# Layer 3 edge rows: six dense rows per half instead of five, with the masks, the gap scratch and the transpose banks rearranged to make room

A Trainium2 kernel in raw Bass, reviewed for correctness before it was run.

## The reference

~~~python
import numpy as np
import jax
import jax.numpy as jnp
def _softmax(x, axis=-1):
    return jax.nn.softmax(x, axis=axis)
def _gelu(x):
    return jax.nn.gelu(x, approximate=True)
def _silu(x):
    return jax.nn.silu(x)
def _sigmoid(x):
    return jax.nn.sigmoid(x)
def _layernorm(x, axis=-1, eps=1e-05):
    m = jnp.mean(x, axis=axis, keepdims=True)
    v = jnp.var(x, axis=axis, keepdims=True)
    return (x - m) / jnp.sqrt(v + eps)
def _scatter_add(tgt, idx, src, axis=0):
    return tgt.at[idx].add(src)
def _segment_sum(src, seg, n):
    return jax.ops.segment_sum(src, seg, n)
kernel_name = 'mk_gnn_preln_d4_gnn_r8_92187a'
def setup_inputs(seed: int=0):
    np.random.seed(seed)
    _w = jnp.asarray
    def _rec_inputs():
        import jax
        import jax.numpy as jnp
        _gk = jax.random.key(seed)
        x = -0.000202 + 1 * jax.random.normal(jax.random.fold_in(_gk, 1), (6250, 64), jnp.float32)
        _s = jax.random.randint(jax.random.fold_in(_gk, 2), (100000,), 0, 6250, jnp.int32)
        _d = jax.random.randint(jax.random.fold_in(_gk, 3), (100000,), 0, 6250, jnp.int32)
        _loop = jnp.arange(6250, dtype=jnp.int32)
        src = jnp.concatenate([_s, _d, _loop])
        dst = jnp.concatenate([_d, _s, _loop])
        _o = jnp.argsort(dst, stable=True)
        src = src[_o]
        dst = dst[_o]
        edge_attr_48 = 5.93493e-05 + 1.00006 * jax.random.normal(jax.random.fold_in(_gk, 12), (206250, 48), jnp.float32)
        edge_type_3 = jax.random.randint(jax.random.fold_in(_gk, 14), (206250,), 0, 3, jnp.int32)
        return (x, src, dst, edge_attr_48, edge_type_3)
    x, src, dst, edge_attr_48, edge_type_3 = _rec_inputs()
    def _L0_gnn_setup():
        import jax, jax.numpy as jnp
        import numpy as np
        N_NODES = 12500
        N_EDGES = 200000
        NODE_IN = 64
        EDGE_OUT = 48
        HIDDEN = 256
        NODE_OUT = 64
        def scatter_mean(src, index, dim_size):
            s = jax.ops.segment_sum(src, index, num_segments=dim_size)
            cnt = jax.ops.segment_sum(jnp.ones((src.shape[0],), src.dtype), index, num_segments=dim_size)
            return s / jnp.maximum(cnt, 1.0)[:, None]
        key = jax.random.key(seed)
        ks = jax.random.split(key, 8)
        x = jax.random.normal(ks[0], (N_NODES, NODE_IN), dtype=jnp.float32)
        edge_index = jax.random.randint(ks[1], (2, N_EDGES), 0, N_NODES, dtype=jnp.int64)
        edge_attr = jax.random.normal(ks[2], (N_EDGES, EDGE_OUT), dtype=jnp.float32)
        u = jax.random.normal(ks[3], (1, 16), dtype=jnp.float32)
        batch = jnp.zeros((N_NODES,), dtype=jnp.int64)
        fan1 = NODE_IN + EDGE_OUT
        W1 = jax.random.uniform(ks[4], (fan1, HIDDEN), minval=-1.0, maxval=1.0) / np.sqrt(fan1)
        b1 = jax.random.uniform(ks[5], (HIDDEN,), minval=-1.0, maxval=1.0) / np.sqrt(fan1)
        W2 = jax.random.uniform(ks[6], (HIDDEN, NODE_OUT), minval=-1.0, maxval=1.0) / np.sqrt(HIDDEN)
        b2 = jax.random.uniform(ks[7], (NODE_OUT,), minval=-1.0, maxval=1.0) / np.sqrt(HIDDEN)
        return {'x': x, 'edge_index': edge_index, 'edge_attr': edge_attr, 'u': u, 'batch': batch, 'W1': W1, 'b1': b1, 'W2': W2, 'b2': b2}
    _L0_gnn_all = _L0_gnn_setup()
    _L0_gnn_in = {k: v for k, v in _L0_gnn_all.items() if k in ('u', 'W1', 'b1', 'W2', 'b2')}
    del _L0_gnn_all
    def _L1_gnn_setup():
        import jax, jax.numpy as jnp
        import numpy as np
        N_NODES = 12500
        key = jax.random.key(seed)
        k1, k2, k3 = jax.random.split(key, 3)
        x = jax.random.normal(k1, (N_NODES, 64), dtype=jnp.float32)
        edge_index = jax.random.randint(k2, (2, 156250), 0, N_NODES, dtype=jnp.int64)
        W = jax.random.normal(k3, (128, 64), dtype=jnp.float32) * (1.0 / np.sqrt(128.0))
        b = jnp.zeros((64,), dtype=jnp.float32)
        return {'x': x, 'edge_index': edge_index, 'W': W, 'b': b}
    _L1_gnn_all = _L1_gnn_setup()
    _L1_gnn_in = {k: v for k, v in _L1_gnn_all.items() if k in ('W', 'b')}
    del _L1_gnn_all
    def _L2_gnn_setup():
        import jax, jax.numpy as jnp
        import numpy as np
        N, E, D, H = (6250, 62500, 64, 8)
        LN_EPS = 1e-05
        SM_EPS = 1e-16
        SLOPE = 0.2
        def layer_norm(x, g, b):
            mu = jnp.mean(x, axis=-1, keepdims=True)
            var = jnp.mean((x - mu) ** 2, axis=-1, keepdims=True)
            return (x - mu) * jax.lax.rsqrt(var + LN_EPS) * g + b
        key = jax.random.key(seed)
        ks = jax.random.split(key, 12)
        glorot = lambda k, shape: jax.random.normal(k, shape, jnp.float32) * np.sqrt(2.0 / (shape[0] + shape[-1]))
        return {'x': jax.random.normal(ks[0], (N, D), jnp.float32), 'edge_index': jax.random.randint(ks[1], (2, E), 0, N, jnp.int64), 'W_att': glorot(ks[2], (D, H * D)), 'att_src': glorot(ks[3], (H, D)), 'att_dst': glorot(ks[4], (H, D)), 'bias_att': jnp.zeros((D,), jnp.float32), 'W1': glorot(ks[5], (D, 2 * D)), 'b1': jnp.zeros((2 * D,), jnp.float32), 'W2': glorot(ks[6], (2 * D, D)), 'b2': jnp.zeros((D,), jnp.float32), 'ln1_g': jnp.ones((D,), jnp.float32), 'ln1_b': jnp.zeros((D,), jnp.float32), 'ln2_g': jnp.ones((D,), jnp.float32), 'ln2_b': jnp.zeros((D,), jnp.float32)}
    _L2_gnn_all = _L2_gnn_setup()
    _L2_gnn_in = {k: v for k, v in _L2_gnn_all.items() if k in ('W_att', 'att_src', 'att_dst', 'bias_att', 'W1', 'b1', 'W2', 'b2', 'ln1_g', 'ln1_b', 'ln2_g', 'ln2_b')}
    del _L2_gnn_all
    def _L3_gnn_setup():
        import jax, jax.numpy as jnp
        import numpy as np
        N_NODES = 12500
        N_EDGES = 125000
        IN_DIM = 64
        OUT_DIM = 64
        NUM_REL = 3
        key = jax.random.key(seed)
        ks = jax.random.split(key, 6)
        x = jax.random.normal(ks[0], (N_NODES, IN_DIM), dtype=jnp.float32)
        edge_index = jax.random.randint(ks[1], (2, N_EDGES), 0, N_NODES, dtype=jnp.int64)
        edge_type = jax.random.randint(ks[2], (N_EDGES,), 0, NUM_REL, dtype=jnp.int64)
        scale = 1.0 / np.sqrt(IN_DIM)
        W_rel = jax.random.uniform(ks[3], (NUM_REL, OUT_DIM, IN_DIM), dtype=jnp.float32, minval=-scale, maxval=scale)
        W_self = jax.random.uniform(ks[4], (OUT_DIM, IN_DIM), dtype=jnp.float32, minval=-scale, maxval=scale)
        b_self = jax.random.uniform(ks[5], (OUT_DIM,), dtype=jnp.float32, minval=-scale, maxval=scale)
        return {'x': x, 'edge_index': edge_index, 'edge_type': edge_type, 'W_rel': W_rel, 'W_self': W_self, 'b_self': b_self}
    _L3_gnn_all = _L3_gnn_setup()
    _L3_gnn_in = {k: v for k, v in _L3_gnn_all.items() if k in ('W_rel', 'W_self', 'b_self')}
    del _L3_gnn_all
    return {'x': x, 'src': src, 'dst': dst, 'edge_attr_48': edge_attr_48, 'edge_type_3': edge_type_3, 'L0_gnn_u': _L0_gnn_in['u'], 'L0_gnn_W1': _L0_gnn_in['W1'], 'L0_gnn_b1': _L0_gnn_in['b1'], 'L0_gnn_W2': _L0_gnn_in['W2'], 'L0_gnn_b2': _L0_gnn_in['b2'], 'L1_gnn_W': _L1_gnn_in['W'], 'L1_gnn_b': _L1_gnn_in['b'], 'L2_gnn_W_att': _L2_gnn_in['W_att'], 'L2_gnn_att_src': _L2_gnn_in['att_src'], 'L2_gnn_att_dst': _L2_gnn_in['att_dst'], 'L2_gnn_bias_att': _L2_gnn_in['bias_att'], 'L2_gnn_W1': _L2_gnn_in['W1'], 'L2_gnn_b1': _L2_gnn_in['b1'], 'L2_gnn_W2': _L2_gnn_in['W2'], 'L2_gnn_b2': _L2_gnn_in['b2'], 'L2_gnn_ln1_g': _L2_gnn_in['ln1_g'], 'L2_gnn_ln1_b': _L2_gnn_in['ln1_b'], 'L2_gnn_ln2_g': _L2_gnn_in['ln2_g'], 'L2_gnn_ln2_b': _L2_gnn_in['ln2_b'], 'L3_gnn_W_rel': _L3_gnn_in['W_rel'], 'L3_gnn_W_self': _L3_gnn_in['W_self'], 'L3_gnn_b_self': _L3_gnn_in['b_self']}
def reference(x, src, dst, edge_attr_48, edge_type_3, L0_gnn_u, L0_gnn_W1, L0_gnn_b1, L0_gnn_W2, L0_gnn_b2, L1_gnn_W, L1_gnn_b, L2_gnn_W_att, L2_gnn_att_src, L2_gnn_att_dst, L2_gnn_bias_att, L2_gnn_W1, L2_gnn_b1, L2_gnn_W2, L2_gnn_b2, L2_gnn_ln1_g, L2_gnn_ln1_b, L2_gnn_ln2_g, L2_gnn_ln2_b, L3_gnn_W_rel, L3_gnn_W_self, L3_gnn_b_self):
    import jax
    import jax.numpy as jnp
    def _L0_gnn_ref(x, edge_index, edge_attr, u, batch, W1, b1, W2, b2):
        import jax, jax.numpy as jnp
        import numpy as np
        N_NODES = 12500
        N_EDGES = 200000
        NODE_IN = 64
        EDGE_OUT = 48
        HIDDEN = 256
        NODE_OUT = 64
        def scatter_mean(src, index, dim_size):
            s = jax.ops.segment_sum(src, index, num_segments=dim_size)
            cnt = jax.ops.segment_sum(jnp.ones((src.shape[0],), src.dtype), index, num_segments=dim_size)
            return s / jnp.maximum(cnt, 1.0)[:, None]
        edge_attr_agg = scatter_mean(edge_attr, edge_index[0], x.shape[0])
        combined = jnp.concatenate([x, edge_attr_agg], axis=1)
        h = jax.nn.relu(combined @ W1 + b1)
        return h @ W2 + b2
    def _L1_gnn_ref(x, edge_index, W, b):
        import jax, jax.numpy as jnp
        import numpy as np
        N_NODES = 12500
        n = x.shape[0]
        row, col = (edge_index[0], edge_index[1])
        neigh = jax.ops.segment_sum(x[row], col, num_segments=n)
        count = jax.ops.segment_sum(jnp.ones_like(col, dtype=x.dtype), col, num_segments=n)
        count = jnp.where(count == 0, jnp.asarray(1.0, x.dtype), count)
        neigh = neigh / count[:, None]
        x_aggr = jnp.concatenate([x, neigh], axis=-1)
        out = x_aggr @ W + b
        return jax.nn.relu(out)
    def _L2_gnn_ref(x, edge_index, W_att, att_src, att_dst, bias_att, W1, b1, W2, b2, ln1_g, ln1_b, ln2_g, ln2_b):
        import jax, jax.numpy as jnp
        import numpy as np
        N, E, D, H = (6250, 62500, 64, 8)
        LN_EPS = 1e-05
        SM_EPS = 1e-16
        SLOPE = 0.2
        def layer_norm(x, g, b):
            mu = jnp.mean(x, axis=-1, keepdims=True)
            var = jnp.mean((x - mu) ** 2, axis=-1, keepdims=True)
            return (x - mu) * jax.lax.rsqrt(var + LN_EPS) * g + b
        n = x.shape[0]
        h = (x @ W_att).reshape(n, H, D)
        a_src = jnp.einsum('nhc,hc->nh', h, att_src)
        a_dst = jnp.einsum('nhc,hc->nh', h, att_dst)
        loops = jnp.arange(n, dtype=edge_index.dtype)
        src = jnp.concatenate([edge_index[0], loops])
        dst = jnp.concatenate([edge_index[1], loops])
        e = a_src[src] + a_dst[dst]
        e = jnp.where(e > 0, e, SLOPE * e)
        m = jax.ops.segment_max(e, dst, num_segments=n)
        e = jnp.exp(e - m[dst])
        s = jax.ops.segment_sum(e, dst, num_segments=n)
        alpha = e / (s[dst] + SM_EPS)
        msg = alpha[:, :, None] * h[src]
        out = jax.ops.segment_sum(msg, dst, num_segments=n)
        att_out = out.mean(axis=1) + bias_att
        x1 = layer_norm(att_out + x, ln1_g, ln1_b)
        ff = jax.nn.relu(x1 @ W1 + b1) @ W2 + b2
        return layer_norm(ff + x1, ln2_g, ln2_b)
    def _L3_gnn_ref(x, edge_index, edge_type, W_rel, W_self, b_self):
        import jax, jax.numpy as jnp
        import numpy as np
        N_NODES = 12500
        N_EDGES = 125000
        IN_DIM = 64
        OUT_DIM = 64
        NUM_REL = 3
        out = x @ W_self.T + b_self
        src = x[edge_index[0]]
        msg = jnp.zeros((src.shape[0], W_rel.shape[1]), dtype=x.dtype)
        for r in range(W_rel.shape[0]):
            msg = msg + jnp.where((edge_type == r)[:, None], src @ W_rel[r].T, 0.0)
        out = out.at[edge_index[1]].add(msg)
        return jax.nn.relu(out)
    edge_index = jnp.stack([src, dst])
    batch0 = jnp.zeros((6250,), jnp.int32)
    h = jnp.maximum(_layernorm(x, axis=-1), 0.0)
    x = x + _L0_gnn_ref(h, edge_index, edge_attr_48, L0_gnn_u, batch0, L0_gnn_W1, L0_gnn_b1, L0_gnn_W2, L0_gnn_b2)
    h = jnp.maximum(_layernorm(x, axis=-1), 0.0)
    x = x + _L1_gnn_ref(h, edge_index, L1_gnn_W, L1_gnn_b)
    h = jnp.maximum(_layernorm(x, axis=-1), 0.0)
    x = x + _L2_gnn_ref(h, edge_index, L2_gnn_W_att, L2_gnn_att_src, L2_gnn_att_dst, L2_gnn_bias_att, L2_gnn_W1, L2_gnn_b1, L2_gnn_W2, L2_gnn_b2, L2_gnn_ln1_g, L2_gnn_ln1_b, L2_gnn_ln2_g, L2_gnn_ln2_b)
    h = jnp.maximum(_layernorm(x, axis=-1), 0.0)
    x = x + _L3_gnn_ref(h, edge_index, edge_type_3, L3_gnn_W_rel, L3_gnn_W_self, L3_gnn_b_self)
    return x
_drawn_inputs = setup_inputs
def setup_inputs(seed=0):
    import zlib
    import numpy as np
    out = dict(_drawn_inputs(seed))
    spreads = {'L1_gnn_b': (0.0, 0.1),
     'L2_gnn_bias_att': (0.0, 0.1),
     'L2_gnn_b1': (0.0, 0.331),
     'L2_gnn_b2': (0.0, 0.1),
     'L2_gnn_ln1_g': (1.0, 0.2),
     'L2_gnn_ln1_b': (0.0, 0.1),
     'L2_gnn_ln2_g': (1.0, 0.2),
     'L2_gnn_ln2_b': (0.0, 0.1)}
    factors = {'edge_attr_48': 3.158,
     'L2_gnn_att_src': 8.0,
     'L2_gnn_att_dst': 8.0,
     'L3_gnn_b_self': 3.989}
    for name, (base, spread) in spreads.items():
        noise = np.random.default_rng([zlib.crc32(name.encode()), seed]).standard_normal(out[name].shape)
        drawn = base * np.exp(spread * noise) if base else spread * noise
        out[name] = jnp.asarray(drawn.astype(out[name].dtype))
    for name, factor in factors.items():
        out[name] = (out[name] * factor).astype(out[name].dtype)
    return out
~~~

## The kernel before

This version passed the check below.

Parts that the change does not touch are left out, as marked.

~~~python
import concourse.bass as bass
from concourse import mybir
from contextlib import ExitStack
f32, i32, bf16 = mybir.dt.float32, mybir.dt.int32, mybir.dt.bfloat16
ALU = mybir.AluOpType
ACT = mybir.ActivationFunctionType
X = mybir.AxisListType.X
P = 128
D = 64
FE = 48
HEADS = 8
HD = HEADS * D
HALF = 26
NACC = 4
JB = 7
BD = 16
GROUP = 4
QUAD = 8
RING = 6
TRING = 16
TSEMS = 4
SUMS0 = 2
GATES = 8
AHEAD = 6
SPLITS = 3
WORDS = SPLITS * HEADS // 2
ROW = D + 1 + WORDS
KEPT = D + 2
BIG = 1e30
BN = 4
HOTS = 4
GP = 12
HS = 18
NZ = HALF - HS
ZB = 10
LN_EPS = 1e-5
# ... lines 37 to 39 left out
class Chain:
    KINDS = ("c", "hw", "sw") + tuple(f"side{n}{t}" for n in range(4) for t in ("", "hw"))
    UNIT = {k: 1 if k == "c" or k[-1].isdigit() else 16 for k in KINDS}
# ... lines 43 to 45 left out
    def prepare(self):
        used = {s[2] for s in self.steps} | ({"c", "pace"} if self.loops else set())
        self.sem = {k: self.ctx.enter_context(self.nc.semaphore(f"{self.name}_{k}")) for k in sorted(used)}
# ... lines 49 to 61 left out
    def emit(self, engine, eng, i):
        total, count = self.total(), dict.fromkeys(self.KINDS, 0)
        count["c"] = 1 if self.loops else 0
        before = "c"
        for n_step, (e, fn, kind, n, join) in enumerate(self.steps):
            if e == engine:
                if count[before]:
                    eng.wait_ge(self.sem[before], i * total[before] + count[before])
                elif n_step and self.prev:
                    for c in self.prev:
# ... lines 72 to 75 left out
                for k in self.KINDS[3:]:
                    if count[k] and int(k[4]) in [int(n) for n in lanes]:
                        eng.wait_ge(self.sem[k], count[k])
                done = fn(eng, i)
                if done is None:
                    eng.sem_inc(self.sem[kind], n)
                else:
                    for d in done if isinstance(done, list) else [done]:
                        d.then_inc(self.sem[kind], self.UNIT[kind])
            count[kind] += self.UNIT[kind] * n
            if not kind.startswith("side"):
                before = kind
# ... lines 88 to 108 left out
def build(nc, x, src, dst, edge_attr, edge_type, w0a, b0a, w0b, b0b, w1, b1, watt, att_s, att_d, batt, wf1, bf1, wf2,
          bf2, g1, be1, g2, be2, w3, b3, out):
    N, E = x.shape[0], src.shape[0]
    T = -(-E // (P * 2 * HALF)) * 2 * HALF
    EP = P * T
    J = -(-(N + 1) // (P * JB)) * JB
    NP = P * J
    HI = NP // P
    TF = E // P
    REST = E - TF * P
    DUMP = NP
    TAILE = E - (P - 1) * T
    PN, TAILN = N // J, N - N // J * J
    NB = NP // BD
    NQ = -(-(EP // P + NB) // (QUAD * RING)) * RING
    KP = NQ * QUAD
    KW = -(-KP // P)
    TW = -(-T // P)
    TU = -(-T // QUAD)
    NG2 = -(-TU // P)
    BP = NB // 4
    NH = BD * HEADS
    KW4 = -(-(EP // P + NP // BN) // P)
    KP4 = KW4 * P
    HB = HI * BN
    HP = P // 2
    assert TF == T - 1 and 0 < REST < P and 0 < TAILE <= T and HI <= P and PN == P - 1 and 0 < TAILN < J
    def dram(name, shape, dt=f32):
        return nc.dram_tensor(name, shape, dt).ap()
# ... lines 138 to 161 left out
    with top:
        def sb(name, shape, dt=f32, ctx=top):
            return ctx.enter_context(nc.sbuf_tensor(name, shape, dt))
        def sem(name, into=None):
            if into is None:
                return top.enter_context(nc.semaphore(name))
            into.append(nc.alloc_semaphore(name))
# ... lines 169 to 172 left out
        banks = top.enter_context(nc.psum_tensor("banks", [P, 8, 512], f32))
# ... lines 174 to 194 left out
        def normalise(ch, dst_t, src_t, tmp, relu=True, gain=None, shift=None):
            full = [P, J, D]
            s3, q3 = st[:, :].unsqueeze(2), st2[:, :].unsqueeze(2)
            V = "vector"
# ... lines 199 to 265 left out
        prevf = sb("prev_f", [P, 1], f32, c0)
        def load_runs(e, tile, flat):
            body = flat[0:(P - 1) * T].rearrange("(p t) -> p t", t=T)
            d = [e.dma_start(tile[a:b, :], body[a:b, :]) for a, b in rows_of(P - 1)]
            return d + [e.dma_start(tile[P - 1:P, 0:TAILE], flat[(P - 1) * T:E].unsqueeze(0))]
        def node_rows(e, tile, flat, back=False):
            body = flat[0:PN * J, :].rearrange("(p j) f -> p j f", j=J)
            pairs = [(tile[a:b, :, :], body[a:b, :, :]) for a, b in rows_of(PN)]
            pairs.append((tile[PN:PN + 1, 0:TAILN, :], flat[PN * J:N, :].unsqueeze(0)))
            return [e.dma_start(b, a) if back else e.dma_start(a, b) for a, b in pairs]
        ch = chain("setup")
# ... lines 277 to 331 left out
        V = "vector"
# ... lines 333 to 348 left out
        GROUPS = [(r, min(r + 4, HS)) for r in range(0, HS, 4)]
        NG = len(GROUPS)
        assert NG % 2 and 2 * HS % NACC == 0
        W0 = FE + 1
        ZA = -(-J // ZB)
        ZW = [min(ZB, J - a * ZB) * W0 for a in range(ZA)]
        HAT = ps[ZA - 1][:, 448:448 + HI]
# ... lines 356 to 505 left out
        with ExitStack() as ctx:
# ... lines 507 to 515 left out
            ohhi = [sb(f"onehot_hi{h}", [P, HALF, HI], bf16, ctx) for h in range(2)]
            dig = [sb(f"src_digits{h}", [P, NZ, ZA + 1], f32, ctx) for h in range(2)]
            srow = [sb(f"src_rows{h}", [P, HS * P], f32, ctx) for h in range(2)]
            away = [sb(f"dst_digits_negated{n}", [P, HALF], f32, ctx) for n in range(2)]
            gap = [sb(f"digit_distance{n}", [P, 6, w], bf16, ctx) for n, w in enumerate((P, HI))]
            one = sb("one", [P, 1], f32, ctx)
            HOTG = [(k * HALF // NG, (k + 1) * HALF // NG) for k in range(NG)]
            assert max(b - a for a, b in HOTG) <= 6
            TT = -(-(T + HALF) // P)
            LOOPS = T // (2 * HALF)
            room = [part[:, :, :].rearrange("p j f -> p (j f)"), both[:, :, :].rearrange("p j f -> p (j f)")]
            taken = [0, 0]
            def borrow(k, n, dt=f32):
                w = n if dt == f32 or dt == i32 else (n + 1) // 2
                taken[k] += w
                v = room[k][:, taken[k] - w:taken[k]]
                return v if dt == f32 else v.bitcast(dt)[:, 0:n]
            spread0 = [[borrow(0, ZB * W0, bf16).rearrange("p (b f) -> p b f", f=W0) for n in range(SPLITS)] for k in range(2)]
            place0 = [borrow(0, ZA * P, bf16).rearrange("p (a c) -> p a c", c=P) for k in range(2)]
            left0 = [borrow(0, NZ * W0).rearrange("p (r f) -> p r f", f=W0) for n in range(2)]
            high0 = [borrow(1, NZ * W0, bf16).rearrange("p (r f) -> p r f", f=W0) for n in range(2)]
            HH = 2 * LOOPS
            digs = borrow(1, (HH + 1) * NZ * (ZA + 1))
            dig_v = digs[:, 0:HH * NZ * (ZA + 1)].rearrange("p (h r c) -> p h r c", r=NZ, c=ZA + 1)
            dig_i = borrow(1, HH * NZ, i32).rearrange("p (h r) -> p h r", r=NZ)
            dig_p, dig_j, dig_a = (borrow(1, HH * NZ).rearrange("p (h r) -> p h r", r=NZ) for n in range(3))
            src_z = src0f[:, 0:T].rearrange("p (h r) -> p h r", r=HALF)[:, :, HS:HALF]
            l0_sems = []
# ... lines 544 to 560 left out
            with nc.Block() as block:
# ... lines 562 to 659 left out
                def _(e):
# ... lines 661 to 706 left out
                    def spread(hh, h, m):
# ... lines 708 to 712 left out
                        e.tensor_tensor(place0[b], bc(ps[7][:, 0:P].unsqueeze(1), [P, ZA, P]),
                                        bc(dig[h][:, m, 0:ZA].unsqueeze(2), [P, ZA, P]), ALU.is_equal)
                        for n, t in enumerate((pack[h][:, HS + m, :], left0[0][:, m, :], left0[1][:, m, :])):
                            last = e.scalar_tensor_tensor(spread0[b][n], bc(ps[7][:, 0:ZB].unsqueeze(2), [P, ZB, W0]),
                                                          dig[h][:, m, ZA:ZA + 1], bc(t.unsqueeze(1), [P, ZB, W0]),
                                                          ALU.is_equal, ALU.mult)
                        last.then_inc(s_spread, 1)
# ... lines 720 to 757 left out
                def _(e):
# ... lines 759 to 774 left out
                    def hots(hh, h, k):
# ... lines 776 to 780 left out
                        for n, w in enumerate((P, HI)):
                            for r in range(a, b):
                                last = e.activation(gap[n][:, r - a, :], iota[:, 0:w], ACT.Square, bias=away[n][:, r:r + 1])
                        last.then_inc(s_gap, 1)
                        e.wait_ge(s_gap, hh * NG + k + 1)
                        e.activation(ohlo[h][:, a:b, :], gap[0][:, 0:b - a, :], ACT.Relu, bias=one[:, 0:1], scale=-1.0)
                        e.activation(ohhi[h][:, a:b, :], gap[1][:, 0:b - a, :], ACT.Relu, bias=one[:, 0:1], scale=-1.0)\
                         .then_inc(s_hot, 1)
                    def rows(i, h, k):
# ... lines 790 to 794 left out
                    def digits_of(hh, h):
                        e.wait_ge(s_spread, hh * NZ + 1)
                        e.copy(dig[1 - h][:, :, :], digs[:, bass.ds((hh + 1) * NZ * (ZA + 1), NZ * (ZA + 1))]
                               .rearrange("p (r c) -> p r c", c=ZA + 1)).then_inc(s_dig, 1)
                    e.wait_ge(s_digits, 10)
                    e.copy(dig[0][:, :, :], digs[:, 0:NZ * (ZA + 1)].rearrange("p (r c) -> p r c", c=ZA + 1)).then_inc(s_dig, 1)
                    rows(0, 0, 0)
                    with e.Fori(0, LOOPS) as i:
# ... lines 803 to 855 left out
        with ExitStack() as ctx:
# ... lines 857 to 868 left out
            V = "vector"
            NCH = J // JB
            PARTS = [(0, 4), (4, JB)]
# ... lines 872 to 1047 left out
        with ExitStack() as ctx:
            NT = 2 * KW4
            HT = HP - GP
            NQD = HT // 4
            MM = 2 * HI
            CHUNK = [m * MM // (NQD - 1) for m in range(NQD)]
# ... lines 1054 to 1074 left out
            NA = 6
# ... lines 1076 to 1393 left out
        UD = 4
        UH = UD * HEADS
        UNITS = [(g, q) for g in range(4) for q in range(BD // UD)]
        NU = len(UNITS)
# ... lines 1398 to 1415 left out
        EARLY = 1
# ... lines 1417 to 1419 left out
        with ExitStack() as ctx:
# ... lines 1421 to 1452 left out
            NL = 2 * KW + NG2
# ... lines 1454 to 1470 left out
            ROWS = [s * HEADS for s in range(SPLITS)] + [SPLITS * HEADS, SPLITS * HEADS + 4]
# ... lines 1472 to 1474 left out
            NCH = J // JB
            PARTS = [(0, 4), (4, JB)]
# ... lines 1477 to 1881 left out
        ROUNDS = NQ // RING
        HALFQ = QUAD // GROUP
        W1 = D + 1
        with ExitStack() as ctx:
# ... lines 1886 to 1901 left out
            SMALL = 9
# ... lines 1903 to 1921 left out
            SMALL_SUM = "clamped from below where it is made, and the blocks and tiles that it counts are given by the shapes"
            flat = gathered[:, :, :, :].rearrange("p g r f -> p (g r f)")
            LIMIT = (TRING * QUAD - 1) * ROW
# ... lines 1925 to 2186 left out
        with ExitStack() as ctx:
            GR = 4
# ... lines 2189 to 2203 left out
            N_TYP = 1 + 16 * (len(rows_of(P - 1)) + 1)
# ... lines 2205 to 2327 left out
        with ExitStack() as ctx:
# ... lines 2329 to 2340 left out
            NCH = J // JB
            PARTS = [(0, 4), (4, JB)]
            ROUNDS3 = [(j, min(j + 2, JB)) for j in range(0, JB, 2)]
            NR = len(ROUNDS3)
# ... lines 2345 to 2560 left out
                                last = e.matmul(ps[4][:, j * D:(j + 1) * D], hid[:, j * P:(j + 1) * P], wf2_s[:, :],
                                                start=True, stop=True)
                        last.then_inc(s_down, 1)
                    def turn_h(c):
                        e.wait_ge(s_h, c + 1)
                        for k, (a, b) in enumerate(PARTS):
                            e.wait_ge(s_xc, 2 * min(c + 2, NCH - 1) + k + 1)
                            if c:
                                e.wait_ge(s_hc, 2 * (c - 1) + k + 1)
                            for j in range(a, b):
                                last = e.transpose(ps[k][0:D, (j - a) * P:(j - a + 1) * P], hs[:, c * JB + j, :], ident[:, :])
                            last.then_inc(s_ht, 1)
                    def relate(c, k):
                        a, b = ROUNDS3[k]
                        n = NR * c + k
                        e.wait_ge(s_hc, 2 * c + (1 if b <= PARTS[0][1] else 2))
                        if n > 2:
                            e.wait_ge(s_ev, 2 * (n - 2))
                        for j in range(a, b):
                            last = e.matmul(ps[5 + n % 3][:, (j - a) * 4 * D:(j - a + 1) * 4 * D], ht[:, j * P:(j + 1) * P],
                                            w3_s[:, :], start=True, stop=True)
                        last.then_inc(s_mul, 1)
                    e.wait_ge(s_w3, 32)
                    for t in range(1, NCH + 3):
                        if t < NCH + 1:
                            turn_x1(t - 1)
                            up(t - 1)
                            down(t - 1)
                        if t >= 3:
                            turn_h(t - 3)
                            for k in range(NR):
                                relate(t - 3, k)
        with ExitStack() as ctx:
            ND = 5
            NGA = HALF - ND
            LP = T // (2 * HALF)
            NDT = 2 * LP * ND
            SLOTS = HALF + 1
            NJ = J // JB
            WJ = JB * D
            WR = 3 * D
            PAIRS = [(0, 2), (2, 4), (4, ND)]
            NPR = len(PAIRS)
            NPART = 3
            CB = [(c, min(c + P, NDT)) for c in range(0, NDT, P)]
            g = [sb(f"rows_l3_{h}", [P, HALF, D], f32, ctx) for h in range(2)]
            keep, sums = (sb(n, [P, D, SLOTS], f32, ctx) for n in ("same_by_feature", "sums_by_feature"))
            parts3 = sb("h_parts", [P, NPART, J * D], bf16, ctx)
            w3_s = sb("w3_again", [D, 4 * D], f32, ctx)
            dig = sb("dense_digits", [P, 5, NDT], f32, ctx)
            dig_i = sb("dense_digits_i", [P, NDT], i32, ctx)
            code_t = sb("dense_codes_t", [P, len(CB) * P], f32, ctx)
            rowb = [sb(f"dense_code_rows{h}", [P, ND * P], f32, ctx) for h in range(2)]
            hot = [sb(f"dense_onehot{h}", [P, NJ, ND * P], bf16, ctx) for h in range(2)]
            col = sb("dense_columns", [P, NJ], f32, ctx)
            unit = sb("dense_one", [P, 1], f32, ctx)
            mask_j = sb("dense_mask_j", [P, NDT * JB], f32, ctx)
            mask_r = sb("dense_mask_r", [P, NDT * 3], f32, ctx)
            spare = hs[:, :, :].rearrange("p j f -> p (j f)")
            spent = [0]
            def borrow(n):
                spent[0] += n
                return spare[:, spent[0] - n:spent[0]]
            prod = [borrow(WJ).rearrange("p (j f) -> p j f", f=D) for b in range(2)]
            hrow = borrow(ND * D).rearrange("p (m f) -> p m f", f=D)
            hrow_t = [borrow(2 * P)[0:D, :] for k in range(NPR)]
            prod_r = borrow(2 * WR).rearrange("p (m r f) -> p m r f", r=3, f=D)
            gap = borrow(ND * P).bitcast(bf16).rearrange("p (k a) -> p k a", k=2)
            turned = banks[:, 0:4, :].rearrange("p b c -> p (b c)")[:, 0:D * SLOTS].rearrange("p (f s) -> p f s", f=D)
            l3_sems = []
            s_rows = [[sem(f"l3_rows{h}_{n}", l3_sems) for n in range(2)] for h in range(2)]
            LANDED = [-(-NGA // 2), NGA // 2]
            s_st = [sem(f"l3_store{h}", l3_sems) for h in range(2)]
            s_code_row = [sem(f"l3_code_rows{h}", l3_sems) for h in range(2)]
            (s_idx, s_pace, s_turned, s_scan, s_back, s_dig, s_parts, s_code, s_codec, s_codest, s_mask, s_w3, s_hot, s_tile,
             s_masked, s_hrow, s_ht, s_htc, s_rel, s_relm, s_dense, s_col, s_gap) = (sem(f"l3_{n}", l3_sems) for n in (
                "staged", "pace", "turned", "scanned", "turned_back", "digits", "parts", "codes_turned", "codes_copied",
                "codes_stored", "masks", "weights", "onehots", "tiles", "tiles_masked", "h_rows", "h_rows_turned",
                "h_rows_t_copied", "relations", "relations_masked", "dense_rows", "columns", "gaps"))
            HOT_RUNS = [(0, 2), (2, 4), (4, 6), (6, NJ)]
            NH = len(HOT_RUNS)
            def count(i, h):
                return i * 2 + h
            def before(i, h, n=1):
                k = h - n
                return i + k // 2, k % 2
            def real(i, h):
                return not isinstance(i, int) or 0 <= 2 * i + h < 2 * LP
            def sweep(turn, after):
                def run_all(e):
                    for h in range(2):
                        turn(e, 0, h)
                    with e.Fori(0, LP - 2) as i:
                        for h in range(2):
                            turn(e, i + 1, h)
                    for h in range(2):
                        turn(e, LP - 1, h)
                    for h in range(after):
                        turn(e, LP, h)
                return run_all
            def bank_t(k):
                return ps[6][0:D, k * 2 * P:(k + 1) * 2 * P] if k < 2 else ps[7][0:D, 2 * WR:2 * WR + P]
            with nc.Block() as block:
                @block.scalar
                def _(e):
                    def stage_index(hh, h):
                        e.copy(idx[h][:, :], src_i[:, bass.ds(hh * HALF, HALF)]).then_inc(s_idx, 1)
                    def onehots(i, h, lo, hi):
                        n = count(i, h)
                        if lo == 0:
                            e.wait_ge(s_code_row[h], i * 16 + 16)
                            if not isinstance(i, int) or i:
                                e.wait_ge(s_tile, (n - 1) * ND)
                        for q in range(lo, hi):
                            a, b = HOT_RUNS[q]
                            if q or not isinstance(n, int) or n:
                                e.wait_ge(s_hot, n * NH + q)
                            for k in range(a, b):
                                last = e.activation(gap[:, k - a, :], rowb[h][:, :], ACT.Square, bias=col[:, k:k + 1])
                            last.then_inc(s_gap, 1)
                            e.wait_ge(s_gap, n * NH + q + 1)
                            e.activation(hot[h][:, a:b, :], gap[:, 0:b - a, :], ACT.Relu, bias=unit[:, 0:1], scale=-1.0)\
                             .then_inc(s_hot, 1)
                    def body(i, h, more):
                        hh = i * 2 + h
                        if more:
                            onehots(i + 1, h, 0, 2)
                        for n in range(2):
                            e.wait_ge(s_rows[h][n], i * 16 * LANDED[n] + 16 * LANDED[n])
                        e.wait_ge(s_dense, hh * NPR + NPR)
                        e.wait_ge(s_scan, hh + 1)
                        e.copy(turned[:, :, 0], sums[:, :, HALF])
                        e.copy(turned[:, :, 1:SLOTS], g[h][:, :, :].rearrange("p r f -> p f r"))
                        e.copy(keep[:, :, 1:SLOTS], bc(same[:, bass.ds(hh * HALF, HALF)].unsqueeze(1), [P, D, HALF]))\
                         .then_inc(s_turned, 1)
# ... lines 2696 to 2729 left out
                def _(e):
# ... lines 2731 to 2738 left out
                    def load(i, h):
                        e.dma_start(rowb[h][:, :], srct_d[bass.ds(count(i, h) * ND * P, ND * P)].partition_broadcast(P))\
                         .then_inc(s_code_row[h], 16)
                    def store(i, h):
                        e.wait_ge(s_back, count(i, h) + 2)
                        e.dma_start(per_edge(run_d)[:, bass.ds(count(i, h) * HALF, HALF), :], run[h][:, :, :])\
                         .then_inc(s_st[h], 16)
                    def load_ahead(i, h):
                        e.wait_ge(s_hot, count(i, h) * NH + NH)
                        load(i + 1, h)
                    for h in range(2):
# ... lines 2750 to 2765 left out
                def _(e):
# ... lines 2767 to 2771 left out
                    def digits():
                        row, typ, p, j1, code = (dig[:, n, :] for n in range(5))
                        e.tensor_copy(row.rearrange("p (h r) -> p h r", r=ND),
                                      src_i[:, :].rearrange("p (h r) -> p h r", r=HALF)[:, :, NGA:HALF]).then_inc(s_dig, 1)
                        e.wait_ge(s_dig, 1)
# ... lines 2777 to 2794 left out
                        e.wait_ge(s_dig, 10)
                        e.tensor_copy(j1, dig_i[:, :]).then_inc(s_dig, 1)
                        e.wait_ge(s_dig, 11)
                        e.scalar_tensor_tensor(code, j1, float(P), p, ALU.mult, ALU.add)
                        e.scalar_tensor_tensor(row, j1, -float(JB), row, ALU.mult, ALU.add).then_inc(s_dig, 1)
                        e.memset(unit[:, :], 1.0).then_inc(s_col, 1)
                        for k in range(NJ):
                            e.tensor_scalar(col[:, k:k + 1], part_no[:, :], -1.0, -float(k * P), ALU.mult, ALU.add)\
                             .then_inc(s_col, 1)
                        e.wait_ge(s_code, 1)
                        for a, b in CB:
                            e.tensor_copy(code_t[0:b - a, a:a + P], ps[4][0:b - a, a:a + P]).then_inc(s_codec, 1)
                    def split():
                        for n in range(NPART):
                            if n:
                                e.wait_ge(s_parts, 2 * n)
                            e.tensor_copy(parts3[:, n, :], hs[:, :, :].rearrange("p j f -> p (j f)")).then_inc(s_parts, 1)
                            if n < NPART - 1:
                                e.wait_ge(s_parts, 2 * n + 1)
                                flat = hs[:, :, :].rearrange("p j f -> p (j f)")
                                e.tensor_tensor(flat, flat, parts3[:, n, :], ALU.subtract).then_inc(s_parts, 1)
                    def masks():
                        e.wait_ge(s_dig, 12)
                        e.tensor_tensor(mask_j[:, :].rearrange("p (t j) -> p t j", j=JB),
                                        bc(iota[:, 0:JB].unsqueeze(1), [P, NDT, JB]),
                                        bc(dig[:, 0, :].unsqueeze(2), [P, NDT, JB]), ALU.is_equal)
                        e.tensor_tensor(mask_r[:, :].rearrange("p (t r) -> p t r", r=3),
                                        bc(iota[:, 0:3].unsqueeze(1), [P, NDT, 3]),
                                        bc(dig[:, 1, :].unsqueeze(2), [P, NDT, 3]), ALU.is_equal).then_inc(s_mask, 1)
                    def link_and_bias():
                        e.tensor_scalar(link[:, :, :], link[:, :, :], linkf[:, 0:1], None, ALU.is_equal)
                        e.tensor_tensor(own[:, :, :], own[:, :, :], bc(b3_s[:, :].unsqueeze(1), [P, J, D]), ALU.add)
                    def select(i, h, m):
                        t, b = count(i, h) * ND + m, (h + m) % 2
                        k = [m < hi for lo, hi in PAIRS].index(True)
                        e.wait_ge(s_tile, t + 1)
                        e.wait_ge(s_hrow, t + 1)
                        e.tensor_tensor(prod[b][:, :, :], ps[4 + b][:, 0:WJ].rearrange("p (j f) -> p j f", f=D),
                                        bc(mask_j[:, bass.ds(t * JB, JB)].unsqueeze(2), [P, JB, D]), ALU.mult)\
                         .then_inc(s_masked, 1)
                        e.wait_ge(s_masked, t + 3)
                        e.wait_ge(s_ht, count(i, h) * NPR + k + 1)
                        e.tensor_reduce(hrow[:, m, :], prod[b][:, :, :].rearrange("p j f -> p f j"), X, ALU.add)\
                         .then_inc(s_hrow, 1)
                    def turned_rows(i, h, k):
                        n, w = count(i, h) * NPR + k, PAIRS[k][1] - PAIRS[k][0]
                        e.wait_ge(s_ht, n + NPR + 1)
                        e.wait_ge(s_rel, n + 1)
                        e.tensor_copy(hrow_t[k][:, 0:w * P], bank_t(k)[:, 0:w * P]).then_inc(s_htc, 1)
                    def relation(i, h, k):
                        (lo, hi), n = PAIRS[k], count(i, h) * NPR + k
                        w = hi - lo
                        e.wait_ge(s_rel, n + NPR + 1)
                        if not isinstance(n, int) or n:
                            e.wait_ge(s_dense, n)
                        e.tensor_tensor(prod_r[:, 0:w, :, :],
                                        ps[7][:, 0:w * WR].rearrange("p (m r f) -> p m r f", r=3, f=D),
                                        bc(mask_r[:, bass.ds((count(i, h) * ND + lo) * 3, w * 3)]
                                           .rearrange("p (m r) -> p m r", r=3).unsqueeze(3), [P, w, 3, D]), ALU.mult)\
                         .then_inc(s_relm, 1)
                        e.wait_ge(s_relm, n + 1)
                        if k == 0 and (not isinstance(i, int) or i):
                            e.wait_ge(s_turned, count(i, h) - 1)
                        e.tensor_reduce(g[h][:, NGA + lo:NGA + hi, :],
                                        prod_r[:, 0:w, :, :].rearrange("p m r f -> p m f r"), X, ALU.add).then_inc(s_dense, 1)
                    def scan(i, h):
                        hh = count(i, h)
                        e.wait_ge(s_turned, hh + 1)
                        e.wait_ge(s_back, hh + 1)
                        e.tensor_tensor_scan(sums[:, :, :].rearrange("p f r -> p (f r)"),
                                             keep[:, :, :].rearrange("p f r -> p (f r)"),
                                             turned[:, :, :].rearrange("p f r -> p (f r)"), 0.0, ALU.mult, ALU.add)\
                         .then_inc(s_scan, 1)
                    def turn(e, i, h):
                        last, here = before(i, h), real(i, h)
                        if real(*before(i, h, 2)):
                            scan(*before(i, h, 2))
                        if here:
                            select(i, h, 0)
                        if real(*last):
                            relation(*last, 1)
                            turned_rows(*last, 2)
                        if here:
                            select(i, h, 1)
                        if real(*last):
                            relation(*last, 2)
                        if here:
                            select(i, h, 2)
                            turned_rows(i, h, 0)
                            select(i, h, 3)
                            relation(i, h, 0)
                            select(i, h, 4)
                            turned_rows(i, h, 1)
                        if isinstance(i, int) and i == LP - 1 and h == 0:
                            link_and_bias()
                    digits()
                    split()
                    masks()
                    e.wait_ge(s_mask, 1)
                    sweep(turn, 2)(e)
                @block.tensor
                def _(e):
                    e.sem_inc(s_ht, NPR)
                    e.sem_inc(s_rel, NPR)
                    e.wait_ge(s_dig, 12)
                    for a, b in CB:
                        last = e.transpose(ps[4][0:b - a, a:a + P], dig[:, 4, a:b], ident[:, :])
                    last.then_inc(s_code, 1)
                    e.wait_ge(s_codec, len(CB))
                    e.wait_ge(s_parts, 2 * NPART - 1)
                    e.wait_ge(s_w3, 16)
                    def tile(i, h, m):
                        t, b = count(i, h) * ND + m, (h + m) % 2
                        if m == 0:
                            e.wait_ge(s_hot, count(i, h) * NH + NH)
                        e.wait_ge(s_masked, t + 1)
                        for k in range(NJ):
                            for n in range(NPART):
                                last = e.matmul(ps[4 + b][:, 0:WJ], hot[h][:, k, m * P:(m + 1) * P],
                                                parts3[:, n, k * WJ:(k + 1) * WJ], start=(k == 0 and n == 0),
                                                stop=(k == NJ - 1 and n == NPART - 1))
                        last.then_inc(s_tile, 1)
                    def turn_rows(i, h, k):
                        (lo, hi), n = PAIRS[k], count(i, h) * NPR + k
                        e.wait_ge(s_hrow, count(i, h) * ND + hi + 2)
                        e.wait_ge(s_htc, n + 1)
                        for m in range(lo, hi):
                            last = e.matmul(bank_t(k)[:, (m - lo) * P:(m - lo + 1) * P], hrow[:, m, :], ident[:, :], start=True,
                                            stop=True)
                        last.then_inc(s_ht, 1)
                    def relate(i, h, k):
                        (lo, hi), n = PAIRS[k], count(i, h) * NPR + k
                        e.wait_ge(s_htc, n + NPR + 1)
                        if not isinstance(n, int) or n:
                            e.wait_ge(s_relm, n)
                        for m in range(lo, hi):
                            last = e.matmul(ps[7][:, (m - lo) * WR:(m - lo + 1) * WR], hrow_t[k][:, (m - lo) * P:(m - lo + 1) * P],
                                            w3_s[:, 0:WR], start=True, stop=True)
                        last.then_inc(s_rel, 1)
                    def turn(e, i, h):
                        last, here = before(i, h), real(i, h)
                        if here:
                            tile(i, h, 0)
                        if real(*last):
                            turn_rows(*last, 2)
                            relate(*last, 1)
                        if here:
                            tile(i, h, 1)
                        if real(*last):
                            relate(*last, 2)
                        if here:
                            tile(i, h, 2)
                            turn_rows(i, h, 0)
                            tile(i, h, 3)
                            relate(i, h, 0)
                            tile(i, h, 4)
                            turn_rows(i, h, 1)
                    sweep(turn, 1)(e)
            retire(l3_sems)
        with ExitStack() as ctx:
            res = sb("rel_sum", [P, J, D], f32, ctx)
            NCH = J // JB
            wide = [P, JB, D]
            s_row = [sem(f"nodes3_rows{c}") for c in range(NCH)]
            s_carry, s_keep, s_add, s_both, s_done, s_out = (sem(f"nodes3_{n}") for n in (
                "carried", "masked", "carry_added", "own_added", "summed", "stored"))
            def span(c):
                return slice(c * JB, (c + 1) * JB)
            with nc.Block() as block:
                @block.gpsimd
                def _(e):
                    for j in range(J):
                        e.indirect_dma_start(res[:, j, :], None, run_d,
                                             bass.IndirectOffsetOnAxis(ap=last_i[:, j:j + 1], axis=0))\
                         .then_inc(s_row[j // JB], 16)
                @block.tensor
                def _(e):
                    for c in range(NCH):
                        for j in range(JB):
                            last = e.matmul(ps[c][:, j * D:(j + 1) * D], link[:, c * JB + j, :], run[1][:, HALF - 1, :],
                                            start=True, stop=True)
                        last.then_inc(s_carry, 1)
                @block.vector
                def _(e):
                    for c in range(NCH):
                        part3 = res[:, span(c), :]
                        e.wait_ge(s_row[c], 16 * JB)
                        e.tensor_tensor(part3, part3, bc(nonempty[:, span(c)].unsqueeze(2), wide), ALU.mult)\
                         .then_inc(s_keep, 1)
                        e.wait_ge(s_carry, c + 1)
                        e.wait_ge(s_keep, c + 1)
# ... lines 2986 to 3007 left out
def kernel(**inputs):
# ... lines 3009 to 3026 left out
    for name, a in given.items():
        a = _np.ascontiguousarray(a)
        arrays[f"in_{name}"] = a
        args.append(nc.dram_tensor(f"in_{name}", a.shape, mybir.dt.from_np(a.dtype), kind="ExternalInput").ap())
    args.append(nc.dram_tensor("out", g["x"].shape, f32, kind="ExternalOutput").ap())
# ... lines 3032 to 3035 left out
~~~

## The change

Each half of 26 edge slots takes some source rows by indirect gather and the rest by one-hot matmuls. The change moves one more row per half from the gather to the dense path (`ND = 6`, `NGA = 20`), so that the third pair becomes a full pair. To make room, the 0/1 masks become bf16, the one-hot scratch `gap` moves from `hs` into the finished digit rows of `dig`, and the third pair's transposes move from the tail of bank 7 to the unused columns of bank 3. Tile parity becomes `m % 2` because six is even, and a sixth `tile`/`select` closes each turn.

~~~diff
--- before.py
+++ after.py
@@ -2590,9 +2590,9 @@
                             turn_h(t - 3)
                             for k in range(NR):
                                 relate(t - 3, k)
         with ExitStack() as ctx:
-            ND = 5
+            ND = 6
             NGA = HALF - ND
             LP = T // (2 * HALF)
             NDT = 2 * LP * ND
             SLOTS = HALF + 1
@@ -2613,10 +2613,10 @@
             rowb = [sb(f"dense_code_rows{h}", [P, ND * P], f32, ctx) for h in range(2)]
             hot = [sb(f"dense_onehot{h}", [P, NJ, ND * P], bf16, ctx) for h in range(2)]
             col = sb("dense_columns", [P, NJ], f32, ctx)
             unit = sb("dense_one", [P, 1], f32, ctx)
-            mask_j = sb("dense_mask_j", [P, NDT * JB], f32, ctx)
-            mask_r = sb("dense_mask_r", [P, NDT * 3], f32, ctx)
+            mask_j = sb("dense_mask_j", [P, NDT * JB], bf16, ctx)
+            mask_r = sb("dense_mask_r", [P, NDT * 3], bf16, ctx)
             spare = hs[:, :, :].rearrange("p j f -> p (j f)")
             spent = [0]
             def borrow(n):
                 spent[0] += n
@@ -2624,9 +2624,9 @@
             prod = [borrow(WJ).rearrange("p (j f) -> p j f", f=D) for b in range(2)]
             hrow = borrow(ND * D).rearrange("p (m f) -> p m f", f=D)
             hrow_t = [borrow(2 * P)[0:D, :] for k in range(NPR)]
             prod_r = borrow(2 * WR).rearrange("p (m r f) -> p m r f", r=3, f=D)
-            gap = borrow(ND * P).bitcast(bf16).rearrange("p (k a) -> p k a", k=2)
+            gap = dig[:, 2:5, :].rearrange("p n t -> p (n t)")[:, 0:ND * P].bitcast(bf16).rearrange("p (k a) -> p k a", k=2)
             turned = banks[:, 0:4, :].rearrange("p b c -> p (b c)")[:, 0:D * SLOTS].rearrange("p (f s) -> p f s", f=D)
             l3_sems = []
             s_rows = [[sem(f"l3_rows{h}_{n}", l3_sems) for n in range(2)] for h in range(2)]
             LANDED = [-(-NGA // 2), NGA // 2]
@@ -2658,9 +2658,9 @@
                     for h in range(after):
                         turn(e, LP, h)
                 return run_all
             def bank_t(k):
-                return ps[6][0:D, k * 2 * P:(k + 1) * 2 * P] if k < 2 else ps[7][0:D, 2 * WR:2 * WR + P]
+                return ps[6][0:D, k * 2 * P:(k + 1) * 2 * P] if k < 2 else ps[3][0:D, 2 * P:4 * P]
             with nc.Block() as block:
                 @block.scalar
                 def _(e):
                     def stage_index(hh, h):
@@ -2824,9 +2824,9 @@
                     def link_and_bias():
                         e.tensor_scalar(link[:, :, :], link[:, :, :], linkf[:, 0:1], None, ALU.is_equal)
                         e.tensor_tensor(own[:, :, :], own[:, :, :], bc(b3_s[:, :].unsqueeze(1), [P, J, D]), ALU.add)
                     def select(i, h, m):
-                        t, b = count(i, h) * ND + m, (h + m) % 2
+                        t, b = count(i, h) * ND + m, m % 2
                         k = [m < hi for lo, hi in PAIRS].index(True)
                         e.wait_ge(s_tile, t + 1)
                         e.wait_ge(s_hrow, t + 1)
                         e.tensor_tensor(prod[b][:, :, :], ps[4 + b][:, 0:WJ].rearrange("p (j f) -> p j f", f=D),
@@ -2884,8 +2884,9 @@
                             select(i, h, 3)
                             relation(i, h, 0)
                             select(i, h, 4)
                             turned_rows(i, h, 1)
+                            select(i, h, 5)
                         if isinstance(i, int) and i == LP - 1 and h == 0:
                             link_and_bias()
                     digits()
                     split()
@@ -2903,9 +2904,9 @@
                     e.wait_ge(s_codec, len(CB))
                     e.wait_ge(s_parts, 2 * NPART - 1)
                     e.wait_ge(s_w3, 16)
                     def tile(i, h, m):
-                        t, b = count(i, h) * ND + m, (h + m) % 2
+                        t, b = count(i, h) * ND + m, m % 2
                         if m == 0:
                             e.wait_ge(s_hot, count(i, h) * NH + NH)
                         e.wait_ge(s_masked, t + 1)
                         for k in range(NJ):
@@ -2948,8 +2949,9 @@
                             tile(i, h, 3)
                             relate(i, h, 0)
                             tile(i, h, 4)
                             turn_rows(i, h, 1)
+                            tile(i, h, 5)
                     sweep(turn, 1)(e)
             retire(l3_sems)
         with ExitStack() as ctx:
             res = sb("rel_sum", [P, J, D], f32, ctx)
~~~

## The check

The check is the build for the chip, then a run in the instruction-level simulator with its race detector on. The run must end, and the outputs must be finite and agree with the reference within bounds. The ways it can end:

A. it passes
B. a data race: two accesses to the same memory (SBUF, PSUM or DRAM) that nothing orders, a PSUM bank conflict among them
C. a semaphore race: a wait that different increments can meet, or an increment or clear that is not ordered with a wait and can change what the wait sees
D. deadlock or hang: instructions wait on each other for ever, whether the build finds the cycle, the simulator stops, or the run times out
E. NaN or inf turns up in an output or on the way
F. wrong values: finite, but they differ from the reference by more than the check allows
G. a read of memory that was never written or still holds another tile's data, or an access out of bounds
H. the build refuses the kernel: no space, an operand or instruction that the hardware rules do not allow, or a check of the builder such as low-precision accumulation
I. the chip stops the program with an error

## The review, before the run

Sizes: T = 1612, J = 49, LP = 31, so there are 62 halves. NDT = 372, `CB` still has three chunks, `PAIRS` = (0,2), (2,4), (4,6), `LANDED` = [10, 10].

**Bank 3 (least trust).** `turned` is 64·27 = 1728 floats from bank 0 on, so it fills banks 0 to 2 and columns 0..191 of bank 3. `bank_t(2)` is now `ps[3][0:D, 2 * P:4 * P]`, columns 256..511 of the same bank. The bytes are disjoint. The Trainium skill's "PSUM — Partial Sum Buffer" says two engines collide per bank and 32-partition quadrant, whatever the columns. TensorE writes partitions 0..63, and the ScalarE copies and the VectorE scan cover all 128. Before the change TensorE stayed out of banks 0 to 3 in this phase.

Call the half c.
- TensorE runs `turn_rows(c-1, 2)` in turn c, after `tile(c, 0)`.
- It waits for `s_hrow` up to `select(c-1, 5)` and for `s_htc` up to `turned_rows(c-2, 2)`.
- VectorE runs `scan(c-2)` after `select(c-1, 5)`, at the head of its turn c. Neither wait covers that scan.
- Inside the loop, `tile(c, 0)` also waits for `s_hot` of half c. The ScalarE code that finishes those one-hots is partly hidden. It probably orders the `turned` copies, but only orders the scan if it first waits for `s_scan`.

The tail does not depend on hidden code. `sweep(turn, 1)` calls the TensorE turn at (LP, 0), where `here` is false, so there is no tile and no `s_hot` wait. `turn_rows(61, 2)` writes bank 3 as soon as `select(61, 5)` signals. At that moment VectorE is free to start `scan(60)`, which reads bank 3. ScalarE's `e.copy(turned[:, :, 1:SLOTS], ...)` for half 60 has no edge to this write either. Both pairs are unordered and can overlap in time.

The other bank 3 pairs are ordered. `body(c-1)` waits for all of `s_dense` of that half, which follows `turned_rows(c-1, 2)`. VectorE's scan and `turned_rows` share one engine.

**Other banks.** t = 6·count + m has parity m, so `m % 2` is right in both `tile` and `select`. In bank 6, `relate(c,0)` waits for `turned_rows(c,0)` before `turn_rows(c,1)`, and `relate(c,1)` comes before the next `turn_rows(c+1,0)`. Bank 7 now holds only relation products in 384 columns, guarded by `s_relm`.

**Counts and deadlock.** `tile` t needs `select` t−2, and `turn_rows(c-1,2)` needs six `hrow` rows, finished before the next turn's VectorE work. `turned_rows(c,1)` precedes `select(c,5)`, and `relate(c,1)` comes a turn later. No cycle was found. There are still three `s_dense` per half.

**`gap` in `dig`.** It takes 768 floats of the 1116 in rows 2..4, giving bf16 [2, 768]. Rows 0 and 1, which `masks()` reads, are untouched. The last users of p, j1 and code finish before the `s_dig` 12, `s_code`, `s_codec`, store, load, `s_code_row` chain that lets ScalarE write. Safe.

**Space.** Borrowed from `hs`: 896 + 384 + 768 + 384 = 2432 of 3136 floats. Named SBUF tensors grow by about 1.1 KiB net per partition after the mask saving. The outer allocations are hidden, so some build risk remains.

**Dtypes and numerics.** 0 and 1 are exact in bf16. VectorE already mixes fp32 and bf16 in `split()`. Mask starts stay 2-byte aligned. `hrow_t[2]` already had 256 columns. The dense arithmetic is unchanged.

**Indices.** The code rows read 372·128 words of `srct_d`, whose declaration is hidden. The gather loop must follow `NGA`, as `LANDED` does.

Chances: A 20%, B 66%, C 2%, D 2%, E 1%, F 2%, G 2%, H 4%, I 1%.

Forecast: B

## The result

The version failed with a data race.

~~~text
PsumBankConflict: PSUM bank conflict (core 0): PE WRITE(banks) and the earlier DVE READ(banks) both use PSUM bank 3, partitions 0-31, and nothing orders them: the earlier instruction is DVE instruction #14468 and engine PE is only synchronized with DVE instructions through #14467. Two engines may not access one 2048-byte PSUM bank within the same 32-partition quadrant at the same time, reads included and whether or not their bytes overlap (here partitions 0-127 on DVE and 0-63 on PE): the bank is one single-ported RAM per partition and the hardware does not arbitrate. On trn2 the NEFF runs to completion and NRT reports TRAINIUM_NC_ERROR_TYPE_PSUM_COLLISION (NRT_EXEC_COMPLETED_WITH_ERR, code 1004), a colliding read can return corrupted data and a colliding Activation or DVE write is mostly dropped; measured for every pairing of a PE write, an Activation read or write and a DVE read or write in one block, clean across quadrants and across banks. Order the two with a semaphore wait, or put them on different banks. (neuron-cc's scheduler fences such pairs, in a pass concourse does not run; Tile serializes the accesses to each PSUM bank.)
Prior Instruction I-22490 : DVE TensorScalarPtr wait:S[l3_turned_back]>=R[DVE_tmp_22486] out=[dt.float32@sums_by_feature_set:[[1728, 128], [1, 1728]]] in=[dt.float32@same_by_feature_set:[[1728, 128], [1, 1728]], 0, dt.float32@banks_set:[[4096, 128], [1, 1728]]] op0=AluOpType.mult reverse0=False op1=AluOpType.add reverse1=False apply_transpose=False is_tensor_scalar_addr=False is_scalar_tensor_tensor=True is_tensor_tensor_scan=True negate_second_output=False  update:S[l3_scanned]++1
Current Instruction I-23331 :  PE Matmult wait:S[l3_h_rows_t_copied]>=R[PE_tmp_23328] out=[dt.float32@banks_set+1792:[[4096, 64], [1, 128]]] in=[dt.float32@ident_set:[[128, 128], [1, 128]], dt.float32@h_nodes_set+1152:[[3136, 128], [1, 64]]] start_tensor_calc=True stop_tensor_calc=True tile_size=(128, 64) tile_position=(0, 0) 
~~~

## The repair

A later version passed the same check. Against the failing version:

~~~diff
--- before.py
+++ after.py
@@ -2653,19 +2653,19 @@
                     with e.Fori(0, LP - 2) as i:
                         for h in range(2):
                             turn(e, i + 1, h)
                     for h in range(2):
                         turn(e, LP - 1, h)
                     for h in range(after):
                         turn(e, LP, h)
                 return run_all
             def bank_t(k):
-                return ps[6][0:D, k * 2 * P:(k + 1) * 2 * P] if k < 2 else ps[3][0:D, 2 * P:4 * P]
+                return ps[6][0:D, k % 2 * 2 * P:(k % 2 + 1) * 2 * P]
             with nc.Block() as block:
                 @block.scalar
                 def _(e):
                     def stage_index(hh, h):
                         e.copy(idx[h][:, :], src_i[:, bass.ds(hh * HALF, HALF)]).then_inc(s_idx, 1)
                     def onehots(i, h, lo, hi):
                         n = count(i, h)
                         if lo == 0:
                             e.wait_ge(s_code_row[h], i * 16 + 16)
@@ -2912,19 +2912,19 @@
                         for k in range(NJ):
                             for n in range(NPART):
                                 last = e.matmul(ps[4 + b][:, 0:WJ], hot[h][:, k, m * P:(m + 1) * P],
                                                 parts3[:, n, k * WJ:(k + 1) * WJ], start=(k == 0 and n == 0),
                                                 stop=(k == NJ - 1 and n == NPART - 1))
                         last.then_inc(s_tile, 1)
                     def turn_rows(i, h, k):
                         (lo, hi), n = PAIRS[k], count(i, h) * NPR + k
                         e.wait_ge(s_hrow, count(i, h) * ND + hi + 2)
-                        e.wait_ge(s_htc, n + 1)
+                        e.wait_ge(s_htc, n + (3, 1, 2)[k])
                         for m in range(lo, hi):
                             last = e.matmul(bank_t(k)[:, (m - lo) * P:(m - lo + 1) * P], hrow[:, m, :], ident[:, :], start=True,
                                             stop=True)
                         last.then_inc(s_ht, 1)
                     def relate(i, h, k):
                         (lo, hi), n = PAIRS[k], count(i, h) * NPR + k
                         e.wait_ge(s_htc, n + NPR + 1)
                         if not isinstance(n, int) or n:
                             e.wait_ge(s_relm, n)
~~~

## Which parts matter

Each of these was run through the same check:

- only the part of the repair at lines 2662 to 2662 (from `return ps[6][0:D, k * 2 * P:(k + 1) * 2 * P] if k < 2 else ps[3][0:D, `) of the failing version: passed the check
- only the part of the repair at lines 2921 to 2921 (from `e.wait_ge(s_htc, n + 1)`) of the failing version: failed with a data race, as before

## Why

The faulting line is the new `bank_t`: `... if k < 2 else ps[3][0:D, 2 * P:4 * P]`. It puts the third pair's transposes in bank 3, columns 256..511. `turned` is 64·27 = 1728 floats from bank 0 on, so it already holds columns 0..191 of that bank. No byte is shared, but the bank and the quadrants of partitions 0..63 are.

The message fits this exactly.
- The PE output `banks_set+1792` is 3·512 + 256, the start of `bank_t(2)`.
- Its input `h_nodes_set+1152` is `hrow` row 4. The two `prod` buffers take 896 floats of `hs`, and 896 + 4·64 = 1152. Row 4 is `lo` of `PAIRS[2]`, so this is the first matmul of `turn_rows(*last, 2)`.
- The DVE instruction is the `tensor_tensor_scan` in `scan`. It reads all 1728 floats of `turned`.

In turn c, VectorE runs `scan(c-2)` directly after the last `select(c-1, 5)`. TensorE runs `tile(c, 0)` and then `turn_rows(c-1, 2)`. The latter waits for `e.wait_ge(s_hrow, count(i, h) * ND + hi + 2)`, which the reduce of `select(c-1, 5)` meets, and for `e.wait_ge(s_htc, n + 1)`, which concerns an earlier `turned_rows`. Neither covers the scan. The tool says PE is synchronised through DVE #14467 while the scan is #14468. That fits a PE ordered up to that reduce and one instruction short of the scan.

Both waits printed with the pair compare against registers. Both instructions therefore belong to the `Fori` body of `sweep`, where counts are not Python integers. The trip cannot be read from the message. So the `s_hot` wait in `tile(c, 0)` did not order the scan in the loop either. The tail pair, `turn_rows(61, 2)` against `scan(60)`, has the same gap by the code, but the check stopped earlier and did not show it.

The move had a reason. With `ND = 6` the third pair has two rows and needs 256 columns. Its old place, `ps[7]` from column 2·192 = 384, has only 128 left.

The repair's first line, `return ps[6][0:D, k % 2 * 2 * P:(k % 2 + 1) * 2 * P]`, passed alone. TensorE no longer writes banks 0 to 3 in this phase, so the conflicting pair is gone: a cure, not a silenced check. Pairs 0 and 2 now share columns 0..255 of bank 6, and orders already present protect them:
- `turn_rows(c, 2)` waits for the reduce of `select(c, 5)`. VectorE issues that after `turned_rows(c, 0)` and `turned_rows(c, 1)`.
- `turn_rows(c+1, 0)` follows `relate(c, 2)` on TensorE, and that waits for `turned_rows(c, 2)`.
- `turn_rows(c, 1)` follows `relate(c, 0)`, which waits for `turned_rows(c, 0)`.

The repair's second line, `e.wait_ge(s_htc, n + (3, 1, 2)[k])`, failed alone with a data race. For the third pair it waits for `turned_rows(c-1, 0)`, which VectorE issues before the scan, and the bank stays shared. Beside the first line it states the reuse distance of the shared columns explicitly: n−1 for pair 0, n−3 for pair 1, n−2 for pair 2. The waits above already imply it, so this check does not need it.

The bf16 masks, `gap` inside `dig`, the `m % 2` parity and the sixth `tile`/`select` are unchanged in the version that passed. They are not the cause. Keeping bank 3 and making `turn_rows(c-1, 2)` wait on `s_scan` for `scan(c-2)` would be another way (not run).

Whether ScalarE's copies into `turned` were also unordered against this write is not settled by the run. The check stops at the first pair.

## On a chip

The fault can do harm on a chip whenever the two overlap in time. The Trainium skill's "PSUM — Partial Sum Buffer" says the hardware does not arbitrate such a pair: the run ends with status 1004 and a colliding read can return wrong data, which here would enter the running sums. How often the timing makes them overlap is not shown: TensorE runs the matmuls of `tile(c, 0)` before the waits of `turn_rows(c-1, 2)`, and the message gives no times.

## The review in hindsight

The review forecast B and named the pair that the tool reported, `turn_rows(c-1, 2)` against `scan(c-2)` in bank 3. The deciding step was to compare by bank and quadrant instead of by byte. It then listed what each wait of `turn_rows` covers: "Neither wait covers that scan."

Its firm case was the tail, because "`tile(c, 0)` also waits for `s_hot` of half c" and the rest of that ScalarE code is left out. The reported pair has register waits, so it lies in the loop. Visible lines go part of the way there: `body` waits with `e.wait_ge(s_scan, hh + 1)` before the copies into `turned`, while `scan` of the same half waits for those copies. That wait can therefore cover only the scans of earlier halves. Whether a later line of `body` waited for the scan could not be read, so the caution was fair.

Its finding that bank 7 and bank 6 were ordered, and its clearing of `gap`, the masks and the parity, agree with the run that repaired only the bank line.

## What to carry to other kernels

When scratch is moved into the unused columns of a PSUM bank, list every engine that touches any column of that bank in the same phase, and find a wait for each pair in the same 32-partition quadrant. Disjoint bytes do not help. A wait on an engine's last useful result does not cover the next instruction that engine issues. Where a bank already has its writer and reader ordered, reusing its columns can need no new wait, as bank 6 showed here, but each new write still has to be checked against the reads before and after it.
